# A change to a kernel

A Trainium2 kernel in raw Bass. Each change is traced through the code before it is run; then its result is given, and at the end why.

## The inputs

From the reference program:

~~~python
kernel_name = 'mk_dlrm_tower_d1_rec_r8_3c3762'
~~~

The reference program's inputs, by name, type and shape:

~~~text
r_dense_features: float32 [2048, 128]
ids: int32 [2048, 26]
tbl_0: float32 [125000, 128]
tbl_1: float32 [1250, 128]
tbl_2: float32 [1250, 128]
tbl_3: float32 [1250, 128]
tbl_4: float32 [1250, 128]
tbl_5: float32 [12500, 128]
tbl_6: float32 [1000, 128]
tbl_7: float32 [12500, 128]
tbl_8: float32 [1000, 128]
tbl_9: float32 [1250, 128]
tbl_10: float32 [1000, 128]
tbl_11: float32 [1000, 128]
tbl_12: float32 [12500, 128]
tbl_13: float32 [1250, 128]
tbl_14: float32 [12500, 128]
tbl_15: float32 [12500, 128]
tbl_16: float32 [12500, 128]
tbl_17: float32 [1000, 128]
tbl_18: float32 [1250, 128]
tbl_19: float32 [1000, 128]
tbl_20: float32 [12500, 128]
tbl_21: float32 [1000, 128]
tbl_22: float32 [12500, 128]
tbl_23: float32 [1250, 128]
tbl_24: float32 [1250, 128]
tbl_25: float32 [1000, 128]
W_top1: float32 [607, 512]
b_top1: float32 [512]
W_top2: float32 [512, 256]
b_top2: float32 [256]
W_top3: float32 [256, 1]
~~~

## The kernel

This version passes the check below.

~~~python
from contextlib import ExitStack
import concourse.bass as bass
from concourse import mybir
BATCH, TABLES, D = 2048, 26, 128
HALF, TILE, SPG = 256, 128, 4
JT = TILE // SPG
GPH = HALF // SPG
NHALF = BATCH // HALF
SLOTS = TABLES + 1
COLS = TABLES
ROWS = 32
PAIRS = TABLES * (TABLES + 1) // 2
FCH = 3
FK = PAIRS // FCH
H1, H2 = 512, 256
M1, M2 = H1 // 128, H2 // 128
HOT_ROWS = 1000
HOT_CH = 8
HOT_K = HOT_ROWS // HOT_CH
HOT = [6, 8, 10, 11, 17, 19, 21]
GATHERED = [t for t in range(TABLES) if t not in HOT]
ORDER = GATHERED + HOT
NG, NH = len(GATHERED), len(HOT)
TGROUPS = [list(range(a, min(a + 4, NG))) for a in range(0, NG, 4)]
GR = len(TGROUPS)
GB = JT // 4
UNITS = 2
HB = (NH + 1) // 2
RAW = 3
BACK, PAIR, LAYER1, LAYER2, LAYER3, USES = 0, 7, 9, 11, 12, 13
DRAINS = "vavavav" "vv" "aa" "a" "v"
def drained_before(i):
    return DRAINS[:i].count("v"), DRAINS[:i].count("a")
def width(c):
    return TABLES - c
def first_pair(c):
    return sum(width(i) for i in range(c))
def build(nc, ids_tiles, ids_hot, dense_t, tables, w1_dense, w1_pairs, b1, w2, b2, w3, y):
    fp32, f32r, i32 = mybir.dt.float32, mybir.dt.float32r, mybir.dt.int32
    ALU, ACT = mybir.AluOpType, mybir.ActivationFunctionType
    ctx = ExitStack()
    with ctx:
        def sb(name, shape, dt=fp32):
            return ctx.enter_context(nc.sbuf_tensor(name, shape, dt))
        def sem(name):
            return ctx.enter_context(nc.semaphore(name))
        ids_sb = sb("ids_sb", [128, 2 * NHALF + 2, TABLES], i32)
        index = sb("index", [128, 2, TABLES], i32)
        ids_cast = sb("ids_cast", [128, NH * HALF], i32)
        dense = sb("dense", [D, HALF])
        dense_hi, dense_lo = sb("dense_hi", [D, HALF], f32r), sb("dense_lo", [D, HALF], f32r)
        emb = sb("emb", [128, 2, NG * D])
        embT = sb("embT", [D, 2, JT, SPG, ROWS])
        onehot = sb("onehot", [128, UNITS, HOT_CH, HALF], f32r)
        hot_hi = sb("hot_hi", [HOT_K, NH, HOT_CH * D], f32r)
        hot_lo = sb("hot_lo", [HOT_K, NH, HOT_CH * D], f32r)
        row_id = sb("row_id", [128, HOT_CH])
        row_id_i = sb("row_id_i", [128, HOT_CH], i32)
        dots = sb("dots", [128, COLS, GPH])
        pairs_all = sb("pairs", [128, SPG, PAIRS])
        pairs = pairs_all[0:GPH, :, :]
        pairs_hi, pairs_lo = sb("pairs_hi", [FK, FCH, HALF], f32r), sb("pairs_lo", [FK, FCH, HALF], f32r)
        w1d_hi, w1d_lo = sb("w1d_hi", [128, H1], f32r), sb("w1d_lo", [128, H1], f32r)
        w1p_hi, w1p_lo = sb("w1p_hi", [FK, FCH * H1], f32r), sb("w1p_lo", [FK, FCH * H1], f32r)
        w2_hi, w2_lo = sb("w2_hi", [128, M1 * H2], f32r), sb("w2_lo", [128, M1 * H2], f32r)
        w3s = sb("w3s", [128, M2])
        b1s = sb("b1s", [128, M1])
        b2s = sb("b2s", [128, M2])
        h1 = sb("h1", [128, M1 * HALF])
        h1_hi, h1_lo = sb("h1_hi", [128, M1 * HALF], f32r), sb("h1_lo", [128, M1 * HALF], f32r)
        h2 = sb("h2", [128, M2, HALF])
        ys = sb("ys", [128, NHALF * 2])
        ident = sb("ident", [128, 128])
        scrap = sb("scrap", [1, 4])
        raw = [dots[:, :, :].rearrange("p c g -> p (c g)"), pairs_all[:, :, :].rearrange("p s f -> p (s f)"), h1]
        def bank(name):
            return ctx.enter_context(nc.psum_tensor(name, [128, 512], fp32))
        turn_ps = [bank(f"turn_ps{i}") for i in range(2)]
        hot_ps = [bank(f"hot_ps{i}") for i in range(2)]
        dots_ps = [bank(f"dots_ps{i}") for i in range(2)]
        misc_ps = [bank(f"misc_ps{i}") for i in range(2)]
        s_ids, s_out = sem("s_ids"), sem("s_out")
        s_consts = sem("s_consts")
        s_dense = sem("s_dense")
        s_cast = [sem(f"s_cast{i}") for i in range(2)]
        s_raw = [sem(f"s_raw{i}") for i in range(RAW)]
        s_fold = sem("s_fold")
        s_ident, s_rowid, s_rowid_f = sem("s_ident"), sem("s_rowid"), sem("s_rowid_f")
        split_hi, split_lo = sem("split_hi"), sem("split_lo")
        index_ready = [sem(f"index_ready{t}") for t in range(2)]
        gathered = [sem(f"gathered{t}") for t in range(2)]
        turn_full = sem("turn_full")
        turned = sem("turned")
        dense_in = sem("dense_in")
        dense_split_hi, dense_split = sem("dense_split_hi"), sem("dense_split")
        onehot_ready, hot_done = sem("onehot_ready"), sem("hot_done")
        hot_in = sem("hot_in")
        dots_full = sem("dots_full")
        dots_v, dots_a = sem("dots_v"), sem("dots_a")
        misc_full = sem("misc_full")
        misc_v, misc_a = sem("misc_v"), sem("misc_a")
        pairs_hi_ready = sem("pairs_hi_ready")
        h1_hi_ready, h1_ready = sem("h1_hi_ready"), sem("h1_ready")
        block = ctx.enter_context(nc.Block())
        def rows(slot, first, count):
            return embT[:, slot, :, :, first:first + count]
        def dots_part(t, b, s):
            at = t * JT + 4 * b
            return dots[32 * s:32 * s + 32, :, at:at + 4]
        def dots_bank(b, s):
            v = dots_ps[b % 2][32 * s:32 * s + 32, :].rearrange("p (g c) -> p c g", g=4)
            return v[:, s * 32:s * 32 + COLS, :]
        jobs = [(n % RAW, HOT_K, HOT_CH * D, hot_hi[:, n, :], hot_lo[:, n, :]) for n in range(NH)]
        jobs.append((2, 128, M1 * H2, w2_hi[:, :], w2_lo[:, :]))
        jobs.append((1, FK, 2 * H1, w1p_hi[:, 0:2 * H1], w1p_lo[:, 0:2 * H1]))
        jobs.append((2, FK, H1, w1p_hi[:, 2 * H1:3 * H1], w1p_lo[:, 2 * H1:3 * H1]))
        jobs.append((1, 128, H1, w1d_hi[:, :], w1d_lo[:, :]))
        NJ, FOLD = len(jobs), len(jobs) - 1
        def staged(eng, j):
            slot, parts, size = jobs[j][:3]
            eng.wait_ge(s_raw[slot], 16 * sum(job[0] == slot for job in jobs[:j + 1]))
            if j == FOLD:
                eng.wait_ge(s_fold, 1)
            return raw[slot][0:parts, 0:size]
        @block.sync
        def _(sp):
            def load_cast(part, half):
                a, b = (0, UNITS * HALF) if part == 0 else (UNITS * HALF, NH * HALF)
                src = ids_hot[bass.ds(half, 1), a:b]
                sp.dma_start(ids_cast[:, a:b], bass.AP(src.tensor, src.offset, [[0, 128], [1, b - a]]))\
                  .then_inc(s_cast[part], 16)
            def load_dense(half):
                sp.dma_start(dense[:, :], dense_t[bass.ds(half, 1), :, :].rearrange("a d n -> d (a n)"))\
                  .then_inc(s_dense, 16)
            sources = [tables[t].rearrange("(p c) d -> p (c d)", c=HOT_CH) for t in HOT]
            sources.append(w2.rearrange("(a p) n -> p a n", p=128))
            sources.append(w1_pairs[0:2 * FK, :].rearrange("(a p) n -> p a n", a=2))
            sources.append(w1_pairs[2 * FK:3 * FK, :])
            sources.append(w1_dense.rearrange("(a p) n -> p a n", a=2))
            def load_job(j):
                slot, parts, size = jobs[j][:3]
                before = [i for i in range(j) if jobs[i][0] == slot]
                if before:
                    sp.wait_ge(split_lo, before[-1] + 1)
                if j == NH:
                    sp.wait_ge(split_lo, NH)
                if j == FOLD:
                    size = 2 * H1
                out = raw[slot][0:parts, 0:size]
                if len(sources[j].shape) == 3:
                    out = out.rearrange("p (a n) -> p a n", a=sources[j].shape[1])
                sp.dma_start(out, sources[j]).then_inc(s_raw[slot], 16)
            sp.dma_start(ids_sb[:, 0:2 * NHALF, :], ids_tiles).then_inc(s_ids, 16)
            load_cast(0, 0)
            load_job(0)
            load_job(1)
            load_cast(1, 0)
            load_job(2)
            load_dense(0)
            sp.dma_start(w3s[:, :], w3).then_inc(s_consts, 16)
            sp.dma_start(b1s[:, :], b1).then_inc(s_consts, 16)
            sp.dma_start(b2s[:, :], b2).then_inc(s_consts, 16)
            for j in range(3, NH):
                load_job(j)
                if j == 3:
                    sp.wait_ge(onehot_ready, UNITS)
                    load_cast(0, 1)
            for j in range(NH, NJ):
                load_job(j)
            with sp.Fori(0, NHALF) as k:
                sp.wait_ge(onehot_ready, NH * (k + 1))
                load_cast(1, k + 1)
                sp.wait_ge(dense_split, k + 1)
                load_dense(k + 1)
                sp.wait_ge(onehot_ready, NH * (k + 1) + UNITS)
                load_cast(0, k + 2)
            sp.wait_ge(misc_v, DRAINS.count("v") * NHALF + 1)
            sp.dma_start(y, ys[:, :]).then_inc(s_out, 16)
            sp.wait_ge(s_out, 16)
            sp.wait_ge(s_cast[0], 16 * (NHALF + 2))
            sp.wait_ge(s_cast[1], 16 * (NHALF + 1))
            sp.wait_ge(s_dense, 16 * (NHALF + 1))
        @block.gpsimd
        def _(pool):
            pool.iota(row_id_i[:, :], [[1, HOT_CH]], base=0, channel_multiplier=HOT_CH).then_inc(s_rowid, 1)
            pool.memset(ident[:, :], 0.0).then_inc(s_ident, 1)
            pool.wait_ge(s_ident, 1)
            pool.affine_select(out=ident[:, :], in_=ident[:, :], compare_op=ALU.not_equal, fill=1.0,
                               base=0, pattern=[[-1, 128]], channel_multiplier=1).then_inc(s_ident, 1)
            with pool.Fori(0, NHALF) as k:
                for t in range(2):
                    pool.wait_ge(index_ready[t], k + 1)
                    pool.nop(nofuse=True)
                    for n, table in enumerate(GATHERED):
                        pool.indirect_dma_start(
                            emb[:, t, n * D:(n + 1) * D], None, tables[table],
                            bass.IndirectOffsetOnAxis(index[:, t, table:table + 1], 0)).then_inc(gathered[t], 16)
        @block.tensor
        def _(pe):
            def hot(k, n, first):
                b = n // 2
                if n % 2 == 0:
                    pe.wait_ge(hot_in, HB * k + b + 1)
                if first:
                    pe.wait_ge(split_lo, n + 1)
                pe.wait_ge(onehot_ready, NH * k + n + 1)
                out = hot_ps[b % 2][:, (n % 2) * HALF:(n % 2 + 1) * HALF]
                for c in range(HOT_CH):
                    for part in (hot_hi, hot_lo):
                        mm = nc.tensor.matmul(out, part[:, n, c * D:(c + 1) * D],
                                              onehot[0:HOT_K, n % UNITS, c, :],
                                              start=(c == 0 and part is hot_hi),
                                              stop=(c == HOT_CH - 1 and part is hot_lo))
                mm.then_inc(hot_done, 1)
            def turn(k, t, first, last):
                if first == 0:
                    pe.wait_ge(gathered[t], 16 * NG * (k + 1))
                for g, group in list(enumerate(TGROUPS))[first:last]:
                    u = t * GR + g
                    pe.wait_ge(turned, 2 * GR * k + u + 1)
                    for m, n in enumerate(group):
                        mm = nc.tensor.transpose(turn_ps[u % 2][:, m * 128:(m + 1) * 128],
                                                 emb[:, t, n * D:(n + 1) * D], ident[:, :])
                    mm.then_inc(turn_full, 1)
            def gram(k, t):
                pe.wait_ge(turned, 2 * GR * k + GR * (t + 1) + 2)
                pe.wait_ge(dense_in, k + 1)
                pe.wait_ge(hot_in, HB * (k + 1) + 2)
                for b in range(GB):
                    u = t * GB + b
                    pe.wait_ge(dots_v, 2 * GB * k + u + 1)
                    pe.wait_ge(dots_a, 2 * GB * k + u + 1)
                    for m in range(4):
                        group = embT[:, t, 4 * b + m, :, :]
                        out = dots_ps[b % 2][:, m * 128:(m + 1) * 128].rearrange("p (s c) -> p s c", s=SPG)
                        mm = nc.tensor.matmul(out[:, :, 0:COLS], group.rearrange("d s r -> d (s r)"),
                                              group[:, :, 0:COLS], start=True, stop=True)
                    mm.then_inc(dots_full, 1)
            def misc_bank(q, i):
                before = USES - 1 if i == 0 else USES - 2 if i == 1 else i - 2
                done = drained_before(before + 1)
                at = 1 if DRAINS[before] == "a" else 0
                n = DRAINS.count(DRAINS[before])
                pe.wait_ge((misc_v, misc_a)[at], n * q + (1 if i < 2 else done[at] + 1))
                return misc_ps[i % 2]
            def misc_drained(q, i):
                done = drained_before(i)
                pe.wait_ge(misc_v, DRAINS.count("v") * q + done[0] + 1)
                pe.wait_ge(misc_a, DRAINS.count("a") * q + done[1] + 1)
            def back(q, i):
                if i == 0:
                    pe.wait_ge(dots_v, 2 * GB * (q + 1) + 2)
                    pe.wait_ge(dots_a, 2 * GB * (q + 1) + 2)
                ps = misc_bank(q, BACK + i)
                pe.nop(nofuse=True)
                for m, c in enumerate(range(4 * i, min(4 * i + 4, COLS))):
                    mm = nc.tensor.transpose(ps[0:GPH, m * 128:(m + 1) * 128], dots[:, c, :], ident[:, :])
                mm.then_inc(misc_full, 1)
            def pair(q, i):
                if i == 0:
                    misc_drained(q, PAIR)
                ps = misc_bank(q, PAIR + i)
                pe.nop(nofuse=True)
                for f in range(2 * i, min(2 * i + 2, FCH)):
                    for s in range(SPG):
                        at = f % 2 * HALF + s * GPH
                        mm = nc.tensor.transpose(ps[0:FK, at:at + GPH], pairs[:, s, f * FK:(f + 1) * FK],
                                                 ident[0:GPH, 0:GPH])
                mm.then_inc(misc_full, 1)
            def split_product(out, chunks):
                terms = [term for w_hi, w_lo, x_hi, x_lo in chunks for term in ((w_hi, x_hi), (w_hi, x_lo), (w_lo, x_hi))]
                for n, (w, x) in enumerate(terms):
                    mm = nc.tensor.matmul(out, w, x, start=(n == 0), stop=(n == len(terms) - 1))
                return mm
            def layer1(q, i):
                if i == 0:
                    misc_drained(q, LAYER1)
                    pe.wait_ge(split_lo, NJ)
                    pe.wait_ge(dense_split, q + 1)
                ps = misc_bank(q, LAYER1 + i)
                for m in (2 * i, 2 * i + 1):
                    cols = slice(m * 128, (m + 1) * 128)
                    chunks = [(w1d_hi[:, cols], w1d_lo[:, cols], dense_hi[:, :], dense_lo[:, :])]
                    for f in range(FCH):
                        cols = slice(f * H1 + m * 128, f * H1 + (m + 1) * 128)
                        chunks.append((w1p_hi[:, cols], w1p_lo[:, cols], pairs_hi[:, f, :], pairs_lo[:, f, :]))
                    mm = split_product(ps[:, m % 2 * HALF:(m % 2 + 1) * HALF], chunks)
                mm.then_inc(misc_full, 1)
            def layer2(q, m):
                if m == 0:
                    pe.wait_ge(h1_ready, 2 * (q + 1))
                    misc_bank(q, LAYER2)
                ps = misc_ps[LAYER2 % 2]
                chunks = []
                for c in range(M1):
                    cols, x = slice(c * H2 + m * 128, c * H2 + (m + 1) * 128), slice(c * HALF, (c + 1) * HALF)
                    chunks.append((w2_hi[:, cols], w2_lo[:, cols], h1_hi[:, x], h1_lo[:, x]))
                mm = split_product(ps[:, m * HALF:(m + 1) * HALF], chunks)
                if m == M2 - 1:
                    mm.then_inc(misc_full, 1)
            def layer3(q):
                misc_drained(q, LAYER3)
                ps = misc_bank(q, LAYER3)
                for a in range(2):
                    for c in range(M2):
                        mm = nc.tensor.matmul(ps[:, a:a + 1], h2[:, c, a * 128:(a + 1) * 128], w3s[:, c:c + 1],
                                              start=(c == 0), stop=(c == M2 - 1))
                mm.then_inc(misc_full, 1)
            def half(k, first):
                q = None if first else k - 1
                for n in range(4):
                    hot(k, n, first)
                    if not first:
                        for i in range(2 * n, min(2 * n + 2, PAIR)):
                            back(q, i)
                turn(k, 0, 0, 2)
                hot(k, 4, first)
                turn(k, 0, 2, 4)
                if not first:
                    pair(q, 0)
                hot(k, 5, first)
                turn(k, 0, 4, GR)
                if not first:
                    pair(q, 1)
                if NH > 6:
                    hot(k, 6, first)
                if not first:
                    layer1(q, 0)
                if NH > 7:
                    hot(k, 7, first)
                if not first:
                    layer1(q, 1)
                gram(k, 0)
                turn(k, 1, 0, 2)
                if not first:
                    layer2(q, 0)
                turn(k, 1, 2, GR)
                if not first:
                    layer2(q, 1)
                gram(k, 1)
                if not first:
                    layer3(q)
            pe.wait_ge(s_ident, 2)
            half(0, True)
            pe.wait_ge(s_consts, 48)
            with pe.Fori(1, NHALF) as k:
                half(k, False)
            q = NHALF - 1
            for i in range(PAIR):
                back(q, i)
            for i in range(2):
                pair(q, i)
            for i in range(2):
                layer1(q, i)
            for m in range(M2):
                layer2(q, m)
            layer3(q)
        def misc_wait(eng, q, i):
            eng.wait_ge(misc_full, USES * q + i + 1)
        def back_out(eng, copy, q, i):
            misc_wait(eng, q, i)
            for m, c in enumerate(range(4 * i, min(4 * i + 4, COLS))):
                v = misc_ps[i % 2][0:GPH, m * 128:(m + 1) * 128].rearrange("g (s r) -> g s r", s=SPG)
                at = first_pair(c)
                last = copy(pairs[:, :, at:at + width(c)], v[:, :, c + 1:c + 1 + width(c)])
            last.then_inc(misc_v if DRAINS[i] == "v" else misc_a, 1)
        def pair_bank(i):
            w = (min(2 * i + 2, FCH) - 2 * i) * HALF
            return slice(2 * i * HALF, 2 * i * HALF + w), misc_ps[(PAIR + i) % 2][0:FK, 0:w]
        @block.scalar
        def _(act):
            def copy(out, in_):
                return nc.scalar.activation(out, in_, ACT.Copy)
            def split(j):
                data = staged(act, j)
                copy(jobs[j][3], data).then_inc(split_hi, 1)
            def hot_out(k, b):
                w = min(2, NH - 2 * b)
                act.wait_ge(hot_done, NH * k + 2 * b + w)
                for t in range(2):
                    v = hot_ps[b % 2][:, 0:w * HALF].rearrange("d (f t j s) -> d t j s f", f=w, t=2, j=JT)
                    out = copy(rows(t, 1 + NG + 2 * b, w), v[:, t])
                out.then_inc(hot_in, 1)
            def turn_out(k, t, first, last):
                for g, group in list(enumerate(TGROUPS))[first:last]:
                    u = t * GR + g
                    act.wait_ge(turn_full, 2 * GR * k + u + 1)
                    w = len(group)
                    v = turn_ps[u % 2][:, 0:w * 128].rearrange("d (f s j) -> d j s f", f=w, s=SPG)
                    copy(rows(t, 1 + group[0], w), v).then_inc(turned, 1)
            def dots_out(k, t, between={}):
                for b in range(GB):
                    if b in between:
                        between[b]()
                    act.wait_ge(dots_full, 2 * GB * k + t * GB + b + 1)
                    for s in (2, 3):
                        out = copy(dots_part(t, b, s), dots_bank(b, s))
                    out.then_inc(dots_a, 1)
            def pair_hi(q, i):
                misc_wait(act, q, PAIR + i)
                at, ps = pair_bank(i)
                copy(pairs_hi[:, :, :].rearrange("p f n -> p (f n)")[:, at], ps).then_inc(pairs_hi_ready, 1)
            def layer1_out(q, i):
                misc_wait(act, q, LAYER1 + i)
                for m in (2 * i, 2 * i + 1):
                    out = nc.scalar.activation(h1[:, m * HALF:(m + 1) * HALF],
                                               misc_ps[(LAYER1 + i) % 2][:, m % 2 * HALF:(m % 2 + 1) * HALF],
                                               ACT.Relu, bias=b1s[:, m:m + 1])
                out.then_inc(misc_a, 1)
            def layer1_hi(q, i):
                act.wait_ge(misc_a, DRAINS.count("a") * q + drained_before(LAYER1 + i + 1)[1] + 1)
                part = slice(2 * i * HALF, (2 * i + 2) * HALF)
                copy(h1_hi[:, part], h1[:, part]).then_inc(h1_hi_ready, 1)
            def layer2_out(q):
                misc_wait(act, q, LAYER2)
                for m in range(M2):
                    out = nc.scalar.activation(h2[:, m, :], misc_ps[LAYER2 % 2][:, m * HALF:(m + 1) * HALF],
                                               ACT.Relu, bias=b2s[:, m:m + 1])
                out.then_inc(misc_a, 1)
            def dense_hi_out(k):
                act.wait_ge(s_dense, 16 * (k + 1))
                copy(dense_hi[:, :], dense[:, :]).then_inc(dense_split_hi, 1)
            def half(k, first):
                q = None if first else k - 1
                for n in range(4):
                    if n % 2:
                        hot_out(k, n // 2)
                    if not first and 2 * n + 1 < PAIR:
                        back_out(act, copy, q, 2 * n + 1)
                turn_out(k, 0, 0, 4)
                if not first:
                    pair_hi(q, 0)
                turn_out(k, 0, 4, GR)
                hot_out(k, 2)
                if not first:
                    pair_hi(q, 1)
                if NH == 7:
                    hot_out(k, 3)
                if not first:
                    layer1_out(q, 0)
                    layer1_hi(q, 0)
                if NH == 8:
                    hot_out(k, 3)
                if not first:
                    layer1_out(q, 1)
                if first:
                    act.wait_ge(split_lo, NH)
                dots_out(k, 0, {1: lambda: first or layer1_hi(q, 1), 2: lambda: dense_hi_out(k)})
                if first:
                    for j in range(NH, NJ):
                        split(j)
                turn_out(k, 1, 0, GR)
                if not first:
                    layer2_out(q)
                dots_out(k, 1)
            for j in range(NH):
                split(j)
            act.wait_ge(s_consts, 48)
            half(0, True)
            with act.Fori(1, NHALF) as k:
                half(k, False)
            q = NHALF - 1
            for i in range(1, PAIR, 2):
                back_out(act, copy, q, i)
            for i in range(2):
                pair_hi(q, i)
            for i in range(2):
                layer1_out(q, i)
                layer1_hi(q, i)
            layer2_out(q)
        @block.vector
        def _(dve):
            def copy(out, in_):
                return nc.vector.tensor_copy(out, in_)
            def rest(out, full, high):
                return nc.vector.tensor_tensor(out, full, high, ALU.subtract)
            def split(j):
                data = staged(dve, j)
                dve.wait_ge(split_hi, j + 1)
                rest(jobs[j][4], data, jobs[j][3]).then_inc(split_lo, 1)
            def stage(t, tile):
                copy(index[:, t, :], ids_sb[:, bass.ds(tile, 1), :].rearrange("p a f -> p (a f)"))\
                    .then_inc(index_ready[t], 1)
            def stage_next(k, t):
                dve.wait_ge(turn_full, 2 * GR * k + GR * (t + 1))
                stage(t, 2 * k + t + 2)
            def one_hot(n, chunks=range(HOT_CH)):
                ids = ids_cast[0:HOT_K, n * HALF:(n + 1) * HALF]
                for c in chunks:
                    out = nc.vector.tensor_scalar(onehot[0:HOT_K, n % UNITS, c, :], ids, row_id[0:HOT_K, c:c + 1], None,
                                                  ALU.is_equal)
                if c == HOT_CH - 1:
                    out.then_inc(onehot_ready, 1)
            def one_hot_again(k, n):
                dve.wait_ge(hot_done, NH * k + n - UNITS + 1)
                one_hot(n)
            def dense_rows(k):
                dve.wait_ge(s_dense, 16 * (k + 1))
                for t in range(2):
                    v = dense[:, :].rearrange("d (s t j) -> d t j s", s=SPG, t=2)
                    out = copy(rows(t, 0, 1).rearrange("d j s r -> d j (s r)"), v[:, t])
                out.then_inc(dense_in, 1)
            def dots_out(k, t, ahead=False, between=None):
                for b in range(GB):
                    if between and b == 2:
                        between()
                    dve.wait_ge(dots_full, 2 * GB * k + t * GB + b + 1)
                    for s in (0, 1):
                        out = copy(dots_part(t, b, s), dots_bank(b, s))
                    out.then_inc(dots_v, 1)
                    if ahead:
                        if b == 0:
                            dve.wait_ge(hot_done, NH * (k + 1))
                        step = UNITS * HOT_CH // GB
                        one_hot(b * step // HOT_CH, range(b * step % HOT_CH, b * step % HOT_CH + step))
            def pair_lo(q, i):
                dve.wait_ge(pairs_hi_ready, 2 * q + i + 1)
                at, ps = pair_bank(i)
                rest(pairs_lo[:, :, :].rearrange("p f n -> p (f n)")[:, at], ps,
                     pairs_hi[:, :, :].rearrange("p f n -> p (f n)")[:, at]).then_inc(misc_v, 1)
            def h1_lo_out(q, i):
                dve.wait_ge(h1_hi_ready, 2 * q + i + 1)
                part = slice(2 * i * HALF, (2 * i + 2) * HALF)
                rest(h1_lo[:, part], h1[:, part], h1_hi[:, part]).then_inc(h1_ready, 1)
            def result(q):
                misc_wait(dve, q, LAYER3)
                copy(ys[:, bass.ds(2 * q, 2)], misc_ps[LAYER3 % 2][:, 0:2]).then_inc(misc_v, 1)
            def half(k, first):
                q = None if first else k - 1
                dense_rows(k)
                for n in range(2, 6):
                    if first:
                        split(n)
                    else:
                        back_out(dve, copy, q, 2 * n - 4)
                    one_hot_again(k, n)
                for n in (6, 7):
                    if first and n < NH:
                        split(n)
                    if n == 6 and n < NH:
                        one_hot_again(k, n)
                    if not first:
                        pair_lo(q, n - 6)
                    if n == 6:
                        stage_next(k, 0)
                    elif n < NH:
                        one_hot_again(k, n)
                if not first:
                    h1_lo_out(q, 0)
                dve.wait_ge(s_cast[0], 16 * (k + 2))
                def low_parts():
                    if not first:
                        h1_lo_out(q, 1)
                    dve.wait_ge(dense_split_hi, k + 1)
                    rest(dense_lo[:, :], dense[:, :], dense_hi[:, :]).then_inc(dense_split, 1)
                dots_out(k, 0, between=low_parts)
                if first:
                    for j in range(NH, NJ):
                        if j == FOLD:
                            dve.wait_ge(s_raw[jobs[j][0]], 16 * sum(job[0] == jobs[j][0] for job in jobs))
                            v = raw[jobs[j][0]]
                            nc.vector.tensor_tensor(v[:, 0:H1], v[:, 0:H1], v[:, H1:2 * H1], ALU.add).then_inc(s_fold, 1)
                        split(j)
                stage_next(k, 1)
                dots_out(k, 1, ahead=True)
                if not first:
                    result(q)
            nc.vector.memset(rows(0, SLOTS, ROWS - SLOTS), 0.0).then_inc(turned, 2)
            nc.vector.memset(rows(1, SLOTS, ROWS - SLOTS), 0.0).then_inc(hot_in, 2)
            nc.vector.memset(ids_sb[:, 2 * NHALF:, :], 0).then_inc(dots_v, 2)
            nc.vector.memset(scrap[:, 0:1], 0.0).then_inc(dots_a, 2)
            nc.vector.memset(scrap[:, 1:2], 0.0).then_inc(misc_v, 1)
            nc.vector.memset(scrap[:, 2:3], 0.0).then_inc(misc_a, 1)
            dve.wait_ge(s_ids, 16)
            for t in range(2):
                stage(t, t)
            dve.wait_ge(s_rowid, 1)
            copy(row_id[:, :], row_id_i[:, :]).then_inc(s_rowid_f, 1)
            dve.wait_ge(s_rowid_f, 1)
            dve.wait_ge(s_cast[0], 16)
            for n in range(UNITS):
                one_hot(n)
                split(n)
            dve.wait_ge(s_cast[1], 16)
            half(0, True)
            with dve.Fori(1, NHALF) as k:
                dve.wait_ge(s_cast[1], 16 * (k + 1))
                half(k, False)
            q = NHALF - 1
            for i in range(0, PAIR, 2):
                back_out(dve, copy, q, i)
            for i in range(2):
                pair_lo(q, i)
            for i in range(2):
                h1_lo_out(q, i)
            result(q)
def kernel(**inputs):
    import numpy as _np
    import concourse.bacc as _bacc
    from concourse import mybir as _mybir
    from concourse.bass_utils import run_bass_kernel_spmd as _run
    a = {name: _np.asarray(v) for name, v in inputs.items()}
    perm = []
    for c in range(COLS):
        for r in range(c + 1, SLOTS):
            if c == 0:
                perm.append(D + ORDER[r - 1])
            else:
                f, g = sorted((ORDER[c - 1], ORDER[r - 1]))
                perm.append(D + TABLES + f * (TABLES - 1) - f * (f - 1) // 2 + g - f - 1)
    w1 = a["W_top1"]
    ids = a["ids"].reshape(NHALF // 2, SPG, 2, 2, JT, TABLES)
    ids_tiles = ids.transpose(1, 4, 0, 2, 3, 5).reshape(TILE, 2 * NHALF, TABLES)
    ids_hot = ids[..., HOT].transpose(0, 2, 5, 3, 4, 1).reshape(NHALF, NH * HALF)
    dense = a["r_dense_features"].reshape(NHALF // 2, SPG, 2, GPH, D).transpose(0, 2, 4, 1, 3).reshape(NHALF, D, HALF)
    arrays = {
        "ids_tiles": ids_tiles,
        "ids_hot": _np.concatenate([ids_hot, ids_hot[:2]]),
        "dense_t": _np.concatenate([dense, dense[:1]]),
        "w1_dense": _np.concatenate([w1[:D], w1[-D:]]),
        "w1_pairs": w1[perm],
        "b1": a["b_top1"].reshape(-1, 128).T,
        "w2": a["W_top2"],
        "b2": a["b_top2"].reshape(-1, 128).T,
        "w3": a["W_top3"].reshape(-1, 128).T,
    }
    arrays.update({f"tbl_{t}": a[f"tbl_{t}"] for t in range(TABLES)})
    nc = _bacc.Bacc("TRN2", target_bir_lowering=False, num_devices=1)
    h = {}
    for name in arrays:
        arrays[name] = _np.ascontiguousarray(arrays[name])
        h[name] = nc.dram_tensor(name, arrays[name].shape, _mybir.dt.from_np(arrays[name].dtype), kind="ExternalInput").ap()
    y = nc.dram_tensor("y", (128, NHALF * 2), _mybir.dt.float32, kind="ExternalOutput").ap()
    build(nc, h["ids_tiles"], h["ids_hot"], h["dense_t"], [h[f"tbl_{t}"] for t in range(TABLES)], h["w1_dense"],
          h["w1_pairs"], h["b1"], h["w2"], h["b2"], h["w3"], y)
    r = _run(nc, [arrays], core_ids=[0])
    out = r.results[0]["y"].reshape(2, GPH, NHALF // 2, 2, 2)
    return _np.ascontiguousarray(out.transpose(2, 4, 0, 3, 1)).reshape(BATCH, 1)
~~~

## The check

Each version is built for the chip and then run in the instruction-level simulator with its race detector on. The run must end, and the outputs must be finite and agree with the reference within bounds. A version can fail by a data race, a semaphore race, a deadlock, NaN or inf, wrong values, a read of memory that it has not written, or a refusal by the build. The simulator fills memory that was never written with NaN and refuses most reads of bytes that still belong to an earlier tile.

## Change 1, to the kernel above

~~~diff
--- before.py
+++ after.py
@@ -10,8 +10,12 @@
 COLS = TABLES
 ROWS = 32
 PAIRS = TABLES * (TABLES + 1) // 2
+CPAIRS = COLS // 2
+MERGED = sum(TABLES - 1 - c for c in range(0, COLS, 2))
+REST = MERGED - 128
+POS = 128 + 64
 FCH = 3
-FK = PAIRS // FCH
+FK = [128, 128, 64 + REST]
 H1, H2 = 512, 256
 M1, M2 = H1 // 128, H2 // 128
 HOT_ROWS = 1000
@@ -27,14 +31,14 @@
 UNITS = 2
 HB = (NH + 1) // 2
 RAW = 3
-BACK, PAIR, LAYER1, LAYER2, LAYER3, USES = 0, 7, 9, 11, 12, 13
-DRAINS = "vavavav" "vv" "aa" "a" "v"
+BACK, PAIR, LAYER1, LAYER2, LAYER3, USES = 0, 4, 6, 8, 9, 10
+DRAINS = "vava" "vv" "aa" "a" "v"
 def drained_before(i):
     return DRAINS[:i].count("v"), DRAINS[:i].count("a")
-def width(c):
-    return TABLES - c
-def first_pair(c):
-    return sum(width(i) for i in range(c))
+def width(cp):
+    return TABLES - 1 - 2 * cp
+def first_merged(cp):
+    return sum(width(i) for i in range(cp))
 def build(nc, ids_tiles, ids_hot, dense_t, tables, w1_dense, w1_pairs, b1, w2, b2, w3, y):
     fp32, f32r, i32 = mybir.dt.float32, mybir.dt.float32r, mybir.dt.int32
     ALU, ACT = mybir.AluOpType, mybir.ActivationFunctionType
@@ -57,11 +61,11 @@
         row_id = sb("row_id", [128, HOT_CH])
         row_id_i = sb("row_id_i", [128, HOT_CH], i32)
         dots = sb("dots", [128, COLS, GPH])
-        pairs_all = sb("pairs", [128, SPG, PAIRS])
-        pairs = pairs_all[0:GPH, :, :]
-        pairs_hi, pairs_lo = sb("pairs_hi", [FK, FCH, HALF], f32r), sb("pairs_lo", [FK, FCH, HALF], f32r)
+        pairs_all = sb("pairs_all", [128, HOT_CH * D])
+        pairs = pairs_all[:, 0:SPG * POS].rearrange("p (s f) -> p s f", s=SPG)
+        pairs_hi, pairs_lo = sb("pairs_hi", [128, FCH, HALF], f32r), sb("pairs_lo", [128, FCH, HALF], f32r)
         w1d_hi, w1d_lo = sb("w1d_hi", [128, H1], f32r), sb("w1d_lo", [128, H1], f32r)
-        w1p_hi, w1p_lo = sb("w1p_hi", [FK, FCH * H1], f32r), sb("w1p_lo", [FK, FCH * H1], f32r)
+        w1p_hi, w1p_lo = sb("w1p_hi", [128, FCH * H1], f32r), sb("w1p_lo", [128, FCH * H1], f32r)
         w2_hi, w2_lo = sb("w2_hi", [128, M1 * H2], f32r), sb("w2_lo", [128, M1 * H2], f32r)
         w3s = sb("w3s", [128, M2])
         b1s = sb("b1s", [128, M1])
@@ -72,7 +76,7 @@
         ys = sb("ys", [128, NHALF * 2])
         ident = sb("ident", [128, 128])
         scrap = sb("scrap", [1, 4])
-        raw = [dots[:, :, :].rearrange("p c g -> p (c g)"), pairs_all[:, :, :].rearrange("p s f -> p (s f)"), h1]
+        raw = [dots[:, :, :].rearrange("p c g -> p (c g)"), pairs_all, h1]
         def bank(name):
             return ctx.enter_context(nc.psum_tensor(name, [128, 512], fp32))
         turn_ps = [bank(f"turn_ps{i}") for i in range(2)]
@@ -112,8 +116,8 @@
             return v[:, s * 32:s * 32 + COLS, :]
         jobs = [(n % RAW, HOT_K, HOT_CH * D, hot_hi[:, n, :], hot_lo[:, n, :]) for n in range(NH)]
         jobs.append((2, 128, M1 * H2, w2_hi[:, :], w2_lo[:, :]))
-        jobs.append((1, FK, 2 * H1, w1p_hi[:, 0:2 * H1], w1p_lo[:, 0:2 * H1]))
-        jobs.append((2, FK, H1, w1p_hi[:, 2 * H1:3 * H1], w1p_lo[:, 2 * H1:3 * H1]))
+        jobs.append((1, 128, 2 * H1, w1p_hi[:, 0:2 * H1], w1p_lo[:, 0:2 * H1]))
+        jobs.append((2, FK[2], H1, w1p_hi[0:FK[2], 2 * H1:3 * H1], w1p_lo[0:FK[2], 2 * H1:3 * H1]))
         jobs.append((1, 128, H1, w1d_hi[:, :], w1d_lo[:, :]))
         NJ, FOLD = len(jobs), len(jobs) - 1
         def staged(eng, j):
@@ -134,8 +138,8 @@
                   .then_inc(s_dense, 16)
             sources = [tables[t].rearrange("(p c) d -> p (c d)", c=HOT_CH) for t in HOT]
             sources.append(w2.rearrange("(a p) n -> p a n", p=128))
-            sources.append(w1_pairs[0:2 * FK, :].rearrange("(a p) n -> p a n", a=2))
-            sources.append(w1_pairs[2 * FK:3 * FK, :])
+            sources.append(w1_pairs[0:256, :].rearrange("(a p) n -> p a n", a=2))
+            sources.append(w1_pairs[256:, :])
             sources.append(w1_dense.rearrange("(a p) n -> p a n", a=2))
             def load_job(j):
                 slot, parts, size = jobs[j][:3]
@@ -237,7 +241,7 @@
                                               group[:, :, 0:COLS], start=True, stop=True)
                     mm.then_inc(dots_full, 1)
             def misc_bank(q, i):
-                before = USES - 1 if i == 0 else USES - 2 if i == 1 else i - 2
+                before = (i - 2) % USES
                 done = drained_before(before + 1)
                 at = 1 if DRAINS[before] == "a" else 0
                 n = DRAINS.count(DRAINS[before])
@@ -252,20 +256,22 @@
                     pe.wait_ge(dots_v, 2 * GB * (q + 1) + 2)
                     pe.wait_ge(dots_a, 2 * GB * (q + 1) + 2)
                 ps = misc_bank(q, BACK + i)
-                pe.nop(nofuse=True)
-                for m, c in enumerate(range(4 * i, min(4 * i + 4, COLS))):
-                    mm = nc.tensor.transpose(ps[0:GPH, m * 128:(m + 1) * 128], dots[:, c, :], ident[:, :])
+                for m, cp in enumerate(range(4 * i, min(4 * i + 4, CPAIRS))):
+                    mm = nc.tensor.transpose(ps[:, m * 128:(m + 1) * 128],
+                                             dots[:, 2 * cp:2 * cp + 2, :].rearrange("p c g -> p (c g)"), ident[:, :])
                 mm.then_inc(misc_full, 1)
             def pair(q, i):
                 if i == 0:
                     misc_drained(q, PAIR)
                 ps = misc_bank(q, PAIR + i)
-                pe.nop(nofuse=True)
-                for f in range(2 * i, min(2 * i + 2, FCH)):
+                if i == 0:
                     for s in range(SPG):
-                        at = f % 2 * HALF + s * GPH
-                        mm = nc.tensor.transpose(ps[0:FK, at:at + GPH], pairs[:, s, f * FK:(f + 1) * FK],
-                                                 ident[0:GPH, 0:GPH])
+                        mm = nc.tensor.transpose(ps[:, s * 128:(s + 1) * 128], pairs[:, s, 0:128], ident[:, :])
+                else:
+                    for s in reversed(range(SPG)):
+                        nc.tensor.transpose(ps[0:FK[2], s * GPH:(s + 2) * GPH], pairs[:, s, 64:MERGED], ident[:, :])
+                    for s in range(SPG):
+                        mm = nc.tensor.transpose(ps[0:64, (s + 1) * GPH:(s + 3) * GPH], pairs[:, s, 128:POS], ident[:, :])
                 mm.then_inc(misc_full, 1)
             def split_product(out, chunks):
                 terms = [term for w_hi, w_lo, x_hi, x_lo in chunks for term in ((w_hi, x_hi), (w_hi, x_lo), (w_lo, x_hi))]
@@ -283,7 +289,8 @@
                     chunks = [(w1d_hi[:, cols], w1d_lo[:, cols], dense_hi[:, :], dense_lo[:, :])]
                     for f in range(FCH):
                         cols = slice(f * H1 + m * 128, f * H1 + (m + 1) * 128)
-                        chunks.append((w1p_hi[:, cols], w1p_lo[:, cols], pairs_hi[:, f, :], pairs_lo[:, f, :]))
+                        chunks.append((w1p_hi[0:FK[f], cols], w1p_lo[0:FK[f], cols],
+                                       pairs_hi[0:FK[f], f, :], pairs_lo[0:FK[f], f, :]))
                     mm = split_product(ps[:, m % 2 * HALF:(m % 2 + 1) * HALF], chunks)
                 mm.then_inc(misc_full, 1)
             def layer2(q, m):
@@ -311,8 +318,7 @@
                 for n in range(4):
                     hot(k, n, first)
                     if not first:
-                        for i in range(2 * n, min(2 * n + 2, PAIR)):
-                            back(q, i)
+                        back(q, n)
                 turn(k, 0, 0, 2)
                 hot(k, 4, first)
                 turn(k, 0, 2, 4)
@@ -359,14 +365,22 @@
             eng.wait_ge(misc_full, USES * q + i + 1)
         def back_out(eng, copy, q, i):
             misc_wait(eng, q, i)
-            for m, c in enumerate(range(4 * i, min(4 * i + 4, COLS))):
-                v = misc_ps[i % 2][0:GPH, m * 128:(m + 1) * 128].rearrange("g (s r) -> g s r", s=SPG)
-                at = first_pair(c)
-                last = copy(pairs[:, :, at:at + width(c)], v[:, :, c + 1:c + 1 + width(c)])
-            last.then_inc(misc_v if DRAINS[i] == "v" else misc_a, 1)
+            ps = misc_ps[i % 2]
+            cps = range(4 * i, min(4 * i + 4, CPAIRS))
+            for m, cp in enumerate(cps):
+                v = ps[:, m * 128:(m + 1) * 128].rearrange("g (s r) -> g s r", s=SPG)
+                at = first_merged(cp)
+                copy(pairs[:, :, at:at + width(cp)], v[:, :, 2 * cp + 2:2 * cp + 2 + width(cp)])
+            v = ps[0:GPH, 8 * i + 1:8 * i + 2]
+            at = MERGED + 4 * i
+            v = bass.AP(v.tensor, v.offset, [v.ap[0], [ROWS, SPG], [128 + 2, len(cps)]])
+            copy(pairs[0:GPH, :, at:at + len(cps)], v).then_inc(misc_v if DRAINS[i] == "v" else misc_a, 1)
         def pair_bank(i):
-            w = (min(2 * i + 2, FCH) - 2 * i) * HALF
-            return slice(2 * i * HALF, 2 * i * HALF + w), misc_ps[(PAIR + i) % 2][0:FK, 0:w]
+            ps = misc_ps[(PAIR + i) % 2]
+            if i == 0:
+                return (ps[:, :].rearrange("p (s f g) -> p f s g", s=SPG, f=2),
+                        *(x[:, 0:2, :].rearrange("p f (s g) -> p f s g", s=SPG) for x in (pairs_hi, pairs_lo)))
+            return ps[0:FK[2], GPH:GPH + HALF], pairs_hi[0:FK[2], 2, :], pairs_lo[0:FK[2], 2, :]
         @block.scalar
         def _(act):
             def copy(out, in_):
@@ -398,8 +412,8 @@
                     out.then_inc(dots_a, 1)
             def pair_hi(q, i):
                 misc_wait(act, q, PAIR + i)
-                at, ps = pair_bank(i)
-                copy(pairs_hi[:, :, :].rearrange("p f n -> p (f n)")[:, at], ps).then_inc(pairs_hi_ready, 1)
+                ps, high, low = pair_bank(i)
+                copy(high, ps).then_inc(pairs_hi_ready, 1)
             def layer1_out(q, i):
                 misc_wait(act, q, LAYER1 + i)
                 for m in (2 * i, 2 * i + 1):
@@ -425,8 +439,8 @@
                 for n in range(4):
                     if n % 2:
                         hot_out(k, n // 2)
-                    if not first and 2 * n + 1 < PAIR:
-                        back_out(act, copy, q, 2 * n + 1)
+                    if not first and n % 2:
+                        back_out(act, copy, q, n)
                 turn_out(k, 0, 0, 4)
                 if not first:
                     pair_hi(q, 0)
@@ -515,9 +529,8 @@
                         one_hot(b * step // HOT_CH, range(b * step % HOT_CH, b * step % HOT_CH + step))
             def pair_lo(q, i):
                 dve.wait_ge(pairs_hi_ready, 2 * q + i + 1)
-                at, ps = pair_bank(i)
-                rest(pairs_lo[:, :, :].rearrange("p f n -> p (f n)")[:, at], ps,
-                     pairs_hi[:, :, :].rearrange("p f n -> p (f n)")[:, at]).then_inc(misc_v, 1)
+                ps, high, low = pair_bank(i)
+                rest(low, ps, high).then_inc(misc_v, 1)
             def h1_lo_out(q, i):
                 dve.wait_ge(h1_hi_ready, 2 * q + i + 1)
                 part = slice(2 * i * HALF, (2 * i + 2) * HALF)
@@ -531,8 +544,8 @@
                 for n in range(2, 6):
                     if first:
                         split(n)
-                    else:
-                        back_out(dve, copy, q, 2 * n - 4)
+                    elif n in (2, 4):
+                        back_out(dve, copy, q, n - 2)
                     one_hot_again(k, n)
                 for n in (6, 7):
                     if first and n < NH:
@@ -561,6 +574,8 @@
                             v = raw[jobs[j][0]]
                             nc.vector.tensor_tensor(v[:, 0:H1], v[:, 0:H1], v[:, H1:2 * H1], ALU.add).then_inc(s_fold, 1)
                         split(j)
+                    dve.wait_ge(split_lo, NJ)
+                    nc.vector.memset(pairs[:, :, MERGED + CPAIRS:POS], 0.0)
                 stage_next(k, 1)
                 dots_out(k, 1, ahead=True)
                 if not first:
@@ -600,15 +615,20 @@
     from concourse import mybir as _mybir
     from concourse.bass_utils import run_bass_kernel_spmd as _run
     a = {name: _np.asarray(v) for name, v in inputs.items()}
-    perm = []
-    for c in range(COLS):
-        for r in range(c + 1, SLOTS):
+    w1 = a["W_top1"]
+    def weight_rows(found):
+        rows = []
+        for c, r in found:
             if c == 0:
-                perm.append(D + ORDER[r - 1])
+                rows.append(D + ORDER[r - 1])
             else:
                 f, g = sorted((ORDER[c - 1], ORDER[r - 1]))
-                perm.append(D + TABLES + f * (TABLES - 1) - f * (f - 1) // 2 + g - f - 1)
-    w1 = a["W_top1"]
+                rows.append(D + TABLES + f * (TABLES - 1) - f * (f - 1) // 2 + g - f - 1)
+        return w1[rows]
+    even, odd = ([(c + side, r) for c in range(0, COLS, 2) for r in range(c + 2, SLOTS)] for side in (0, 1))
+    even += [(c, c + 1) for c in range(0, COLS, 2)]
+    w1_pairs = [weight_rows(even[:128]), weight_rows(odd[:128]), weight_rows(even[128:]),
+                _np.zeros((POS - len(even), H1), w1.dtype), weight_rows(odd[128:])]
     ids = a["ids"].reshape(NHALF // 2, SPG, 2, 2, JT, TABLES)
     ids_tiles = ids.transpose(1, 4, 0, 2, 3, 5).reshape(TILE, 2 * NHALF, TABLES)
     ids_hot = ids[..., HOT].transpose(0, 2, 5, 3, 4, 1).reshape(NHALF, NH * HALF)
@@ -618,7 +638,7 @@
         "ids_hot": _np.concatenate([ids_hot, ids_hot[:2]]),
         "dense_t": _np.concatenate([dense, dense[:1]]),
         "w1_dense": _np.concatenate([w1[:D], w1[-D:]]),
-        "w1_pairs": w1[perm],
+        "w1_pairs": _np.concatenate(w1_pairs),
         "b1": a["b_top1"].reshape(-1, 128).T,
         "w2": a["W_top2"],
         "b2": a["b_top2"].reshape(-1, 128).T,
~~~

### Trace

1. Hunks in order.
- Constants: CPAIRS, MERGED, REST, POS and a list FK are added. Misc uses become 4 back, 2 pair, 2 layer1, 1 layer2, 1 layer3.
- Buffers: `pairs_all` becomes [128, 1024], `pairs` is a view of 4 x 192 columns, and `pairs_hi/lo` and `w1p_hi/lo` get 128 partitions. `raw[1]` is the handle itself.
- Jobs and sources: the w1 pair rows split at 256.
- `misc_bank`: `before = (i - 2) % USES`.
- `back`, `pair`: two dots columns per transpose, overlapping transposes in bank 1, two `nop`s removed.
- `layer1`: operands sliced to `FK[f]`.
- `half` on PE, ACT and DVE: four back steps.
- `back_out`, `pair_bank`, `pair_hi`, `pair_lo`: new access patterns.
- DVE: a new wait and memset in the first half.
- Host: weight rows permuted, with zero padding.

2. Constants. MERGED = 25+23+...+1 = 169, REST = 41, POS = 192, FK = [128, 128, 105]. Real pairs are 169 even, 169 odd and 13 of form (c, c+1), 351 in all, which equals the old PAIRS. On the host, `even` has 182 entries and `odd` 169. Rows are 128 + 128 + 54 + 10 zeros + 41 = 361, so `w1_pairs[256:]` has 105 = FK[2] rows. The shapes agree.

3. Staging. Job 8 is slot 1, 128 partitions, 1024 columns; its source is `w1_pairs[0:256]` as p, 2, 512. Job 9 is slot 2, 105 partitions, 512 columns, into `w1p_hi[0:105, 1024:1536]`. Job 10 (FOLD) loads 128 x 1024 into slot 1 after `split_lo` reaches 9. The buffer has exactly 1024 columns, so each job fits. `pairs_all` shrinks from 5616 to 4096 bytes per partition, so space is no question.

4. Back transposes. `dots[:, 2cp:2cp+2, :]` merges to 128 contiguous columns (26 x 64 layout), so output partition is side*64+g and column is 32s+r. cp=0 copies r = 2..26 into 0..24. cp=6 has width 13, r = 14..26. cp=12 has width 1, r = 26, at 168. The order matches `(c + side, r)` on the host. All of `dots` on 128 partitions is written by DVE (s 0,1) and ACT (s 2,3), with `dots_v` and `dots_a` waited for in `back(q, 0)`.

5. The (c, c+1) column. For cp = 4i+m the wanted column is 128m + 32s + 8i + 2m + 1. The pattern starts at 8i+1 with steps `[ROWS, SPG]` and `[128 + 2, len(cps)]`, which is exactly that. The largest is i=2, m=3, s=3: 17+390+96 = 503, inside the bank. At i=3 the length is 1 and the target is column 181. It keeps partition dim 0 from `v.ap[0]`, so the later dims are plain element steps.

6. Do partitions 64..127, columns 169..181 of `pairs` get read unwritten? `back_out` writes those columns only for `0:GPH`. The second loop of `pair(q, 1)` transposes `pairs[:, s, 128:POS]`, which includes them. Those bytes lie in `pairs_all`, loaded on all 128 partitions and all 1024 columns by jobs 8 and 10, so they are finite weight data. They emerge in the odd half of the output, followed further in step 7.

7. Overlaps in bank 1 for `pair(q, 1)`. First loop, s=3: columns 192:320, odd half at 256:320. s=2: 128:256, its odd half replaces s=3's even half at 192:256. s=0: 0:128. So 64:320 ends with odd s=0..3, rows 0..104 being pair columns 64..168. Second loop on rows 0..63: s=0 writes 64:192, s=1 writes 128:256, s=3 writes 256:384. Each next s replaces the preceding odd half; s=3's odd half is at 320:384, beyond the read `GPH:GPH + HALF`. Rows 0..63 hold even columns 128..191 and rows 64..104 hold odd columns 128..168, the host's order. Order holds because the Trainium skill's TensorE page states that MATMULs start and complete in program order. Would a later transpose add instead of overwrite? Single transposes into one bank are separate groups; the turns already put four in one bank, but overlap is new. An add would need a transpose without a start flag. The PSUM page describes four packed transposes each with the first flag, which overwrites; the builder's default flag is not printed, and this is the residual risk.

8. `pair(q, 0)`: ps column = s*128 + side*64 + g. `pair_bank` gives p f s g, with f=0 even 0..127 and f=1 odd 0..127, against `pairs_hi[:, 0:2]`. That matches weight chunks 0 and 1. The DVE subtraction has three free dims per operand; the scalar-operand page names three 3-D patterns for `tensor_tensor`. Only one input is in PSUM, so it is legal.

9. The memset. `pairs[:, :, 182:192]` is written after `split_lo >= NJ`; each `split_lo` follows `split_hi`, so both engines' reads of slot 1 are over. It carries no increment. PE first reads it in `pair(0, 1)`, after `misc_v >= 3`, which counts DVE `back_out` 0 and 2 issued after it. VectorE is a strict FIFO and the instruction with the increment is held behind its predecessors, like the uncounted copies ahead of `last` before. `back_out` never touches 182..191, so zeros last through all halves.

10. Semaphore counts. v uses are 0, 2, 4, 5, 9 and a uses 1, 3, 6, 7, 8: five each. Banks are i%2; USES is now even, so `(i - 2) % 10` gives i=0 → 8 (bank 0, `misc_a >= 5q+1`) and i=1 → 9 (bank 1, `misc_v >= 5q+1`). Both are the last of their kind in q-1. i=5 follows use 3: `misc_a >= 5q+3`. Issue order on DVE is back 0, 2, pair_lo 0, 1, result; on ACT back 1, 3, layer1 0, 1, layer2. `layer1_hi(q, 0)` waits `5q+3+1`. `misc_full` runs 10q+1..10q+10 in PE order. The end waits for 5*16... in general `5*NHALF + 1`, with NHALF = 8: 41. The last two sentences agree only with NHALF = 8; the 16 was wrong.

11. Deadlock, k=1, q=0. PE: hot 0, back 0, hot 1, back 1, hot 2. hot 2 needs `onehot_ready` 10. DVE does back_out 0, then one_hot 2 (hot_done 8) and 3 (hot_done 9), both ahead of back_out 2. back 2 needs use 0 drained, already done. back 3 needs use 1, done by ACT after hot_out 0. one_hot 4 waits for hot 2, one_hot 5 for hot 3. No cycle. The tail after the loop does uses 0, 2 on DVE and 1, 3 on ACT through `range(..., PAIR, 2)`, with PAIR = 4.

12. Removed `nop`s. The waits remain; `turn`, `gram` and `layer1` also place several register-valued waits directly before matmuls and transposes. Nothing but spacing depended on the nop in the printed lines.

13. Reuse of buffers. `back_out(q)` rewrites `pairs` after `misc_full >= 10q+1`, which PE raises behind pair(q-1). `pair_hi(q)` follows `misc_drained(q, PAIR)`, so pair_lo(q-1) is over, and layer1(q-1) precedes on PE. `layer1` reads only `0:FK[f]`, all written.

14. Forecast. No fault was found. The riskiest new access is the overlapping transposes into bank 1 reading stale odd-side columns 169..181; `(s + 1) * GPH:(s + 3) * GPH` in ascending s, with the read ending at 320, closes it. Residual risks are the transpose's overwrite flag and the operand dims. The version is expected to pass.

Verdict before the run: it passes the check (chance of passing: 86 in 100).

### Result

The version passed the check.

## Why change 1 passed

A near version failed with a data race:

~~~text
PsumBankConflict: PSUM bank conflict (core 0): PE WRITE(misc_ps1) and the earlier PE WRITE(misc_ps1) both use PSUM bank 7, partitions 0-31, and nothing orders them: the earlier instruction is PE instruction #347 and engine PE is only synchronized with PE instructions through #319. PSUM collision: two Tensor Engine matmuls from different row tiles (stationary operands at SBUF partitions 64 and 0, tiling mode 64x128) write the same PSUM bank quadrant (partitions 0-104 and 0-63) without ordering. The PE array runs different row tiles of one tiling mode concurrently; on trn2 this is NRT error 1004 (PSUM_COLLISION) at 4 or more fp32 columns per matmul and silently wrong sums at 1-2 columns.
[cut]
~~~

From that version to this one (the hunks that bear on the fault; one other is left out):

~~~diff
--- before.py
+++ after.py
@@ -266,12 +265,12 @@
                     misc_drained(q, PAIR)
                 ps = misc_bank(q, PAIR + i)
-                pe.nop(nofuse=True)
-                for s in range(SPG):
-                    if i == 0:
+                if i == 0:
+                    for s in range(SPG):
                         mm = nc.tensor.transpose(ps[:, s * 128:(s + 1) * 128], pairs[:, s, 0:128], ident[:, :])
-                    else:
-                        at = slice(s * GPH, (s + 1) * GPH)
-                        nc.tensor.transpose(ps[0:FK[2], at], pairs[64:128, s, 64:MERGED], ident[64:128, 64:128])
-                        mm = nc.tensor.transpose(ps[0:64, at], pairs[0:64, s, 128:POS], ident[0:64, 0:64])
+                else:
+                    for s in reversed(range(SPG)):
+                        nc.tensor.transpose(ps[0:FK[2], s * GPH:(s + 2) * GPH], pairs[:, s, 64:MERGED], ident[:, :])
+                    for s in range(SPG):
+                        mm = nc.tensor.transpose(ps[0:64, (s + 1) * GPH:(s + 3) * GPH], pairs[:, s, 128:POS], ident[:, :])
                 mm.then_inc(misc_full, 1)
             def split_product(out, chunks):
@@ -382,5 +381,5 @@
                 return (ps[:, :].rearrange("p (s f g) -> p f s g", s=SPG, f=2),
                         *(x[:, 0:2, :].rearrange("p f (s g) -> p f s g", s=SPG) for x in (pairs_hi, pairs_lo)))
-            return ps[0:FK[2], 0:HALF], pairs_hi[0:FK[2], 2, :], pairs_lo[0:FK[2], 2, :]
+            return ps[0:FK[2], GPH:GPH + HALF], pairs_hi[0:FK[2], 2, :], pairs_lo[0:FK[2], 2, :]
         @block.scalar
         def _(act):
@@ -577,5 +576,5 @@
                         split(j)
                     dve.wait_ge(split_lo, NJ)
-                    nc.vector.memset(pairs[0:GPH, :, MERGED + CPAIRS:POS], 0.0)
+                    nc.vector.memset(pairs[:, :, MERGED + CPAIRS:POS], 0.0)
                 stage_next(k, 1)
                 dots_out(k, 1, ahead=True)
~~~

The easiest place to break is `pair(q, 1)`. The even and odd halves sit on partitions 0-63 and 64-127 of `pairs`, yet both must land in bank `misc_ps1`.

The near version transposed `pairs[64:128, s, 64:MERGED]` and then `pairs[0:64, s, 128:POS]` into the same columns. The message names stationary operands at SBUF partitions 64 and 0, mode 64x128, writing partitions 0-104 and 0-63 without ordering. The rule, in the message and on the Trainium skill's PSUM page, is that different row tiles may not write one bank quadrant at once.

Here `pairs[:, s, 64:MERGED]` and `pairs[:, s, 128:POS]` both take all 128 partitions with the full `ident[:, :]`, so there is a single row tile and queue order is enough.

The price is an unwanted half in each output. The first loop runs in `reversed` order, so each later odd half replaces it. The second ascends, so each later even half replaces it. What is left over falls in 0:64 and 320:384, outside `GPH:GPH + HALF`, which is 64:320. The memset now covers all partitions; the second loop reads columns 182 to 191 on the odd side too, though that half of its output is not kept.

On a chip. No chip run of this version is shown, and a pass in the simulator leaves that open.

The trace in hindsight. Step 7 decided it: its column ranges recount correctly. Its reason is true of MATMULs but not sufficient: "Order holds because the Trainium skill's TensorE page states that MATMULs start and complete in program order." The near version's transposes were in program order too and conflicted; order suffices because all eight have stationary operands on the same 128 partitions. The PSUM page's row-tile warning was not applied, so the main risk closed on too weak a ground. Step 10's "5*16" is false and withdrawn there; the value is 5*8 + 1 = 41. The pass settles, in the simulator, the doubts over the transpose's overwrite flag and the operand dims. Step 12's claim about the `nop`s rested on a comparison with other waits in the code, and the pass agrees with it.

To carry over. When transposes or matmuls write the same PSUM bank quadrant, check that their stationary operands occupy the same row tile or that something besides program order orders them, since program order does not protect writes from different row tiles of one tiling mode. If full-height operands bring in an unwanted half, trace which later write covers it or which read range leaves it out.
